# A change to a kernel

A Trainium2 kernel in raw Bass. Each change is traced through the code before it is run; then its result is given, and at the end why.

## The inputs

The reference program's inputs, by name, type and shape:

~~~text
L0_attn_x: float32 [16, 512, 256]
L0_attn_w_qkv: float32 [768, 256]
L0_attn_b_qkv: float32 [768]
L0_attn_w_proj: float32 [256, 256]
L0_attn_b_proj: float32 [256]
L0_attn_pos_independent: float32 [64, 2]
L0_ffn_kernel: bfloat16 [256, 256]
L0_ffn_input_scale: float32 [1]
L0_ffn_kernel_scale: float32 [1]
L0_ffn_bias: bfloat16 [256]
~~~

## The kernel

This version passes the check below. Parts that the changes do not touch are left out, as marked.

~~~python
import itertools
from contextlib import ExitStack
import numpy as np
import concourse.bass as bass
from concourse import mybir
P = 128
B, T, C = 16, 512, 256
H, HD = 16, 16
TT = T // P
CT = C // P
G = 4
HU = H // G
BASE = 2500
EPS = 1e-5
PAIRS = H // 2
ROWS = 4
EXTRA = 34
SLOTS = 12
CHUNKS = 12
ROW = G * SLOTS
WJ = [T - P * j for j in range(TT)]
LAST_SLOT = [3, 7, 11]
QUERY_TILES = [(3,)] * 4 + [(2,)] * 4 + [(1, 0)] * 4
V_AT = [(0, 1), (0, 5)]
T_AT = [(0, 7), (0, 7)]
QK_AT = [(0, 11), (1, 1), (1, 7), (2, 9)]
FF_AT = [(2, 7), (2, 7)]
PJ_AT = [(2, 11), (3, 7)]
PV_AT = [(1, 3), (2, 3), (3, 3), (0, 3)]
MT_AT = [(0, 5), (1, 5), (2, 5), (3, 5)]
V_OUT_AT = [(0, 3), (0, 6)]
XH_AT, XL_AT, XB_AT = [(0, 7), (0, 8)], [(0, 8), (0, 9)], [(0, 9), (0, 10)]
QK_LAG, PJ_LAG = 1, 1
OUT_AT = 3
AH_AT = [(2, 5), (2, 6)]
INVERT_AT, LAST_INVERT_AT = (0, 10), (3, 8)
STATS_AT, AGGR_AT, NORM_AT = [(2, 1), (2, 2), (2, 3), (2, 4)], (2, 5), [(3, 5), (3, 6), (3, 7), (3, 10)]
MAGIC_AT = [(3, 0), (3, 1), (3, 2)]
EARLY = 4
FIRST_UNIT = [[(1 + n // CHUNKS, n % CHUNKS) for n in range(EARLY + a, EARLY + e)]
              for a, e in [(2 * k, 2 * k + 2) for k in range(8)] + [(16 + k, 17 + k) for k in range(4)]]
FIRST_CHUNKS = [0, 1, 4, 5, 8, 9, 2, 3, 6, 7, 10, 11]
ORDER = [job for _, job in sorted([(at, (kind, i)) for kind, ats in (
    ("V", V_AT), ("T", T_AT), ("PV", PV_AT), ("QK", QK_AT), ("FF", FF_AT), ("PJ", PJ_AT), ("MT", MT_AT))
    for i, at in enumerate(ats)])]
assert len(ORDER) % 2 == 0
MISC_BANK = {job: n % 2 for n, job in enumerate(ORDER)}
MASKED = -1.0e30
LEAST = -3.0e38
Q_HI, K_HI = slice(0, 2), slice(0, 3, 2)
Q_LO, K_LO = 2, 1
# ... lines 52 to 58 left out
ALU = mybir.AluOpType
ACT = mybir.ActivationFunctionType
AX_X = mybir.AxisListType.X
def due(jobs, g, k, lag=0):
    return [i for i, (jg, jk) in enumerate(jobs) if SLOTS * jg + jk == SLOTS * g + k - lag]
# ... lines 64 to 71 left out
def build(nc, x, w_qkv, b_qkv, w_proj, b_proj, pos, ffn_w, s_in, s_k, ffn_b, feat_q, feat_k, out):
    with ExitStack() as ctx:
        def sb(name, shape, dt):
            return ctx.enter_context(nc.sbuf_tensor(name, shape, dt))
        def ps(name, shape):
            return ctx.enter_context(nc.psum_tensor(name, shape, F32))
        def sem(name):
            return ctx.enter_context(nc.semaphore(name))
        STK = sb("stacks", [P, PAIRS, 2, T], F32R)
        EXT = sb("low_features", [P, PAIRS // 2, 2, T], F32R)
        PROBS = sb("probs", [P, HU * (T + sum(WJ))], F32)
        X = sb("x_ring", [P, 4, TT, C], F32)
        XN = sb("xn", [P, TT, C], F32)
        XH = sb("xnT_hi", [P, CT, T], F32R)
        XL = sb("xnT_lo", [P, CT, T], F32R)
        QKP = sb("qk_parts", [P, 2, ROWS, 2, T], F32R)
        VA = sb("v_ones", [P, TT, H, HD, 2], F32)
        OT = sb("out_T", [P, T], F32)
        AS = sb("attn", [P, 2, CT, T], F32)
        DEN = sb("denominators", [P, T // 8], F32)
        RDEN = sb("denominators_inv", [P, T // 8], F32)
        AH = sb("attn_hi", [P, CT, T], F32R)
        AL = sb("attn_lo", [P, CT, T], F32R)
        XB = sb("xnT_bf16", [P, CT, T], BF16)
        QZ = sb("quant_work", [P, 2, CT, T], F32)
        QT, QM = QZ[:, 0], QZ[:, 1]
        QE = XN[:, :, :].rearrange("p t c -> p (t c)").rearrange("p (a n) -> p a n", n=T)
        XQ = sb("xq", [P, CT, T], BF16)
        Y1 = XB[:, :, :].rearrange("p a n -> p (a n)").rearrange("p (t c) -> p t c", c=C)
        MX = sb("row_max", [P, 2, HU, TT], F32)
        MXP = sb("row_max_parts", [P, 2, HU, 2, TT], F32R)
        MTS = sb("neg_max_T", [HU * 2 * TT, 2, P], F32R)
        ST6 = sb("bn_six", [P, TT, 6], F32)
        MV = sb("mean_var", [P, TT, 2], F32)
        VE = sb("var_eps", [P, TT], F32)
        RSTD = sb("rstd", [P, TT], F32)
        NH = sb("neg_half", [P, TT], F32)
        NM = sb("neg_mean", [P, TT], F32)
        NMR = sb("neg_mean_rstd", [P, TT], F32)
        WH = sb("w_qkvT_hi", [P, CT, 3 * C], F32R)
        WL = sb("w_qkvT_lo", [P, CT, 3 * C], F32R)
        PH = sb("w_projT_hi", [P, CT, C], F32R)
        PL = sb("w_projT_lo", [P, CT, C], F32R)
        KQ = sb("ffn_w_q", [P, CT, C], BF16)
        IDF = sb("ident_f32", [P, P], F32)
        CMQ = sb("causal_mask_q", [P, T], BF16)
        BQ = sb("b_qkv", [P, 6], F32)
        BP = sb("b_proj", [P, C], F32)
        BF = sb("b_ffn", [P, C], BF16)
        SC = sb("ffn_scales", [P, 5], F32)
        POS = sb("pos_col", [P, 1], F32)
        HEAD = sb("same_head", [P, P], F32)
        ROWC = sb("rows_of_head", [P, 4], F32)
        CSUM = sb("const_bias", [P, 2], F32)
        CPART = sb("const_bias_parts", [P, 5, 2], F32)
        CLO = sb("const_bias_hi", [P, 2], F32R)
        RB = QE
# ... lines 129 to 135 left out
        SB_ = [ps(f"score_{i}", [P, 512]) for i in "abc"]
        STB = [ps(f"scoreT_{i}", [P, 512]) for i in "abc"]
        MBS = [ps("misc_a", [P, 512]), ps("misc_b", [P, 512])]
        w_loaded = sem("qk_weights_loaded")
# ... lines 140 to 153 left out
        ident_steps = sem("identity_steps")
# ... lines 155 to 173 left out
        xb_ready = sem("xnT_bf16_written")
# ... lines 175 to 187 left out
        st_ready = sem("scoresT_in_psum")
        exp_done = sem("exp_done")
        mask_done = sem("probs_masked")
        pv_done = sem("pv_done")
# ... lines 192 to 199 left out
        ah_ready = sem("attn_hi_written")
        al_ready = sem("attn_lo_written")
        v_ready = sem("v_in_psum")
        va_ready = sem("v_written")
        qt_done = sem("quant_t_done")
        qz_done = sem("quant_over_done")
        qk_magic = sem("quant_guard_done")
# ... lines 207 to 229 left out
        def misc_of(kind, i):
            return MBS[MISC_BANK[kind, i]]
        def probs_slot(g, k):
            if k < 8:
                return probs(g, k // 4)[:, k % 4, :]
            o = 2 * HU * T + HU * WJ[1] + (WJ[2] + WJ[3]) * (k % 4)
            return PROBS[:, o:o + WJ[2] + WJ[3]]
        def rows_of(h):
            return slice(64 * (h % 2), 64 * (h % 2) + 64), h // 2
# ... lines 239 to 243 left out
        def send_max(eng, g):
            for h in range(HU):
                eng.dma_start(max_rows(g, h), MTS[2 * TT * h:2 * TT * h + 2 * TT, g % 2, :].bitcast(F32)) \
                    .then_inc(max_loaded[g], 16)
        def wait_alone(eng, always, *pairs):
            held = [(s, v if isinstance(v, int) else eng.compute_val(v)) for s, v in pairs]
            eng.wait_ge(*always)
            for s, v in held:
                eng.wait_ge(s, v)
        recips = nc.dram_tensor("recips", (H, T), F32, kind="Internal").ap()
        def attn_row(b):
            return AS[:, bass.ds(b % 2, 1), :, :].rearrange("p o a n -> p (o a) n")
        def x_slot(b):
            return X[:, bass.ds(b % 4, 1), :, :].rearrange("p o t c -> p (o t) c")
        block = ctx.enter_context(nc.Block())
        @block.sync
        def _(sp):
            def load_x(b):
                sp.dma_start(x_slot(b), x[bass.ds(b, 1), :, :].rearrange("o (t p) c -> p (o t) c", p=P)) \
                    .then_inc(x_loaded, 16)
            def load_stack(b, g):
                for u in (2 * g, 2 * g + 1):
                    r = 32 * (u % 4)
                    sp.dma_start(STK[:, u, :, :].bitcast(F32), QKP[r:r + 32, u // 4, :, :, :].bitcast(F32)) \
                        .then_inc(stack_loaded[g], 16)
            def load_max(b, g):
                sp.wait_ge(mts_ready, 4 * b + g + 1)
                send_max(sp, g)
            def regroup(b, g, early):
                if g == 0 and not early:
                    wait_alone(sp, (w_loaded, 16), (al_ready, b), (rc_ready, b), (ot_ready, 4 * b + g + 1))
                else:
                    sp.wait_ge(ot_ready, 4 * b + g + 1)
                r = 64 * (g % 2)
                sp.dma_start(attn_row(b)[r:r + HU * HD, g // 2, :], OT[0:P:2, :]).then_inc(ot_stored[g % 2], 16)
                sp.dma_start(DEN[32 * g:32 * g + 32, :], OT[1:P:2 * HD, :]).then_inc(den_loaded[g % 2], 16)
            def store_recips(b):
                wait_alone(sp, (w_loaded, 16), (rc_ready, b + 1), (rb_loaded, 32 * (b + 1)))
                sp.dma_start(recips.rearrange("h (e j) -> (h e) j", e=8), RDEN[:, :]).then_inc(rc_stored, 16)
            def spread_recips(b, last):
                if not last:
                    wait_alone(sp, (w_loaded, 16), (rc_stored, 16 * (b + 1)), (t_ready, 2 * (b + 3)))
                else:
                    sp.wait_ge(rc_stored, 16 * (b + 1))
                    sp.wait_ge(qm_done, 2 * B)
                for ct in range(CT):
                    src = recips[8 * ct:8 * ct + 8, :].unsqueeze(1).broadcast_to([8, HD, T])
                    sp.dma_start(RB[:, ct, :], src).then_inc(rb_loaded, 16)
# ... lines 292 to 337 left out
            def store_out(b):
                sp.wait_ge(out_ready, 2 * (b + 1))
                sp.dma_start(out[bass.ds(b - 1, 1), :, :].rearrange("o (t p) c -> p (o t) c", p=P),
                             x_slot(b + 3)).then_inc(out_stored, 16)
            def body(b, first, last, load):
                if first:
                    load_stack(b, 3)
                if load:
                    if not first:
                        sp.wait_ge(out_stored, 16 * b)
                    sp.wait_ge(x_loaded, 16 * (b + 2))
                    load_x(b + 2)
                if not first:
                    sp.wait_ge(st_ready, ROW * b)
                    load_stack(b, 3)
                    regroup(b - 1, 3, False)
                load_max(b, 1)
                if not first:
                    store_recips(b - 1)
                    spread_recips(b - 1, last)
                if not last:
                    wait_alone(sp, (w_loaded, 16), (st_ready, ROW * b + SLOTS),
                               (ql_ready, 4 * (b + 1) + 2))
                    load_stack(b + 1, 0)
                load_max(b, 2)
                regroup(b, 0, first)
                if not last:
                    sp.wait_ge(st_ready, ROW * b + 2 * SLOTS)
                    load_stack(b + 1, 1)
                load_max(b, 3)
                regroup(b, 1, first)
                if not last:
                    wait_alone(sp, (w_loaded, 16), (st_ready, ROW * b + 3 * SLOTS),
                               (ql_ready, 4 * (b + 1) + 4))
                    load_stack(b + 1, 2)
                    load_max(b + 1, 0)
                regroup(b, 2, first)
                if not first and not last:
                    store_out(b)
            body(0, True, False, True)
# ... lines 378 to 393 left out
        def _(pe):
            mm = nc.tensor.matmul
            bank_read = [None, None]
            def done(kind, i, b):
                return {"V": (va_ready, 2 * b + i + 1), "T": (xb_ready, 2 * b + i + 3),
                        "QK": (ql_ready, 4 * b + i + 5), "FF": (y1_ready, 2 * b + i + 1),
                        "PV": (ot_ready, 4 * b + (i + 1) % G), "PJ": (out_ready, 2 * b + i + 1), "MT": (mts_ready, 4 * b + i + 2)}[kind]
            def misc(kind, i, b):
                n = MISC_BANK[kind, i]
                if bank_read[n]:
                    pe.wait_ge(*bank_read[n])
                bank_read[n] = done(kind, i, b)
                return MBS[n]
# ... lines 407 to 412 left out
            def job_T(b, ct):
                if ct == 0:
                    pe.wait_ge(xn_ready, TT * (b + 1))
                bank = misc("T", ct, b - 1)
                for t in range(TT):
                    last = nc.tensor.transpose(bank[:, P * t:P * t + P], XN[:, t, P * ct:P * ct + P], IDF[:, :])
                last.then_inc(t_ready, 1)
            def job_QK(b, m):
                col = P * [0, 2, 1, 3][m]
                if m == 0:
                    pe.wait_ge(xl_ready, 2 * (b + 1))
                bank = misc("QK", m, b - 1)
                split3(bank[:, :], (lambda ct: WH[:, ct, col:col + P], lambda ct: WL[:, ct, col:col + P]),
                       (lambda ct: XH[:, ct, :], lambda ct: XL[:, ct, :]), T).then_inc(qk_ready, 1)
            def by_tokens(bank, i, ah, al, bh, bl):
                for t in (2 * i, 2 * i + 1):
                    o = bank[:, C * (t % 2):C * (t % 2) + C]
                    last = split3(o, (lambda ct: ah[:, ct, P * t:P * t + P], lambda ct: al[:, ct, P * t:P * t + P]),
                                  (bh, bl), C)
                return last
            def job_V(b, i):
                by_tokens(misc("V", i, b), i, XH, XL, lambda ct: WH[:, ct, 2 * C:3 * C], lambda ct: WL[:, ct, 2 * C:3 * C]) \
                    .then_inc(v_ready, 1)
            def job_PJ(b, i):
                if i == 0:
                    pe.wait_ge(al_ready, b + 2)
                by_tokens(misc("PJ", i, b + 1), i, AH, AL, lambda ct: PH[:, ct, :], lambda ct: PL[:, ct, :]).then_inc(pj_ready, 1)
            def job_FF(b, i):
                if i == 0:
                    pe.wait_ge(xq_ready, b + 1)
                    pe.wait_ge(kq_made, 1)
                bank = misc("FF", i, b)
                for t in (2 * i, 2 * i + 1):
                    for ct in range(CT):
                        last = mm(bank[:, C * (t % 2):C * (t % 2) + C], XQ[:, ct, P * t:P * t + P], KQ[:, ct, :],
                                  start=(ct == 0), stop=(ct == CT - 1))
                last.then_inc(ff_ready, 1)
            def job_MT(b, g):
                pe.wait_ge(mh_done, 4 * b + g + 1)
                bank = misc("MT", (g - 1) % G, b if g else b - 1)
                nc.tensor.transpose(bank[0:HU * 2 * TT, 0:P],
                                    MXP[:, g % 2, :, :, :].rearrange("p h i t -> p (h i t)").bitcast(F32),
                                    IDF[:, :]).then_inc(mt_ready, 1)
            def scores(b, g, c, n=None):
                early = n is not None
                n = CHUNKS * g + c if n is None else n
                rows, u = rows_of(HU * g + (c % 4 ^ 1))
                if c == 0 and not early:
                    pe.wait_ge(stack_loaded[g], 32 * (b + 1))
                if n >= 3 or not early:
                    pe.wait_ge(max_done, ROW * b + n - 2)
                o = 0
                for qt in QUERY_TILES[c]:
                    w = P * (qt + 1)
                    last = mm(SB_[n % 3][:, o:o + w], STK[rows, u, 0, P * qt:P * qt + P], STK[rows, u, 1, 0:w],
                              start=True, stop=True)
                    o += w
                    if qt == QUERY_TILES[c][-1]:
                        last.then_inc(s_ready, 1)
                    yield
# ... lines 473 to 495 left out
            def in_turn(*streams):
                streams = list(streams)
                while streams:
                    streams = [x for x in streams if next(x, streams) is not streams]
            def pv(b, g, first):
                if g == 0:
                    pe.wait_ge(va_ready, 2 * (b + 1))
                bank = misc("PV", g, b if g < 3 else b + 1)
                for j in range(TT):
                    pe.wait_ge(mask_done, 12 * b + 3 * g + min(j, 2) + 1)
                    for i in range(HU):
                        last = mm(bank[32 * i:32 * i + 32, P * j:T],
                                  VA[:, j, HU * g + i, :, :].rearrange("p d a -> p (d a)"),
                                  probs(g, j)[:, i, :], start=(j == 0), stop=(j == TT - 1))
                last.then_inc(pv_done, 1)
            pe.sem_inc(pj_ready, 2)
            def warm(n, bank):
                for _ in range(n):
                    mm(bank[:, :], CMQ[:, 0:P], CMQ[:, :], start=True, stop=True)
# ... lines 515 to 550 left out
                    last = mm(STB[0][:, 0:C], BQ[:, 4 + ct:5 + ct].broadcast_to([P, P]), w[:, ct, :].bitcast(F32),
                              start=(ct == 0 and i == 0), stop=(ct == CT - 1 and i == 1))
            last.then_inc(bp_ready, 1)
            warm(6, STB[2])
            pe.wait_ge(first_pair, 16)
            for n, c in enumerate(FIRST_CHUNKS):
                if n == CHUNKS // 2:
# ... lines 558 to 561 left out
                in_turn(scores(0, 1, c))
            pe.wait_ge(consts_made, 2)
            pe.wait_ge(bp_made, 1)
            def body(b, first, last):
                if not first:
                    for n in range(2):
                        job = [x for x in ORDER if MISC_BANK[x] == n][-1]
                        bank_read[n] = done(*job, b - 1)
                for g in range(G):
                    nb, ng = (b, g + 2) if g < 2 else (b + 1, g - 2)
                    ahead = not (last and g >= 2)
                    for k in range(SLOTS):
                        pb, pg = (b, g - 1) if g else (b - 1, 3)
                        if first and g == 0:
                            in_turn(scores_T(b, g, k, first), itertools.chain(*(scores(b, i, c) for i, c in FIRST_UNIT[k])))
                        elif ahead:
                            in_turn(scores_T(b, g, k, first), scores(nb, ng, k))
                        else:
                            in_turn(scores_T(b, g, k, first))
                        if due(MT_AT, g, k) and not (last and g == 3):
                            job_MT(*((b, g + 1) if g < 3 else (b + 1, 0)))
                        if (g, k) == PV_AT[pg] and not (first and g == 0):
                            pv(pb, pg, first)
                        for i in due(V_AT, g, k):
                            job_V(b, i)
                        if not last:
                            for i in due(T_AT, g, k):
                                job_T(b + 1, i)
                            for i in due(QK_AT, g, k):
                                job_QK(b + 1, i)
                        for i in due(FF_AT, g, k):
                            job_FF(b, i)
                        if not first:
                            for i in due(PJ_AT, g, k):
                                job_PJ(b - 1, i)
            body(0, True, False)
            for n in range(2):
                pe.wait_ge(*bank_read[n])
            with pe.Fori(1, B - 1) as b:
                body(b, False, False)
            body(B - 1, False, True)
            pv(B - 1, 3, False)
            banks = [STB[0], STB[1], SB_[0], SB_[1]]
            pe.wait_ge(exp_done, ROW * B)
            pe.wait_ge(al_ready, B + 1)
            for t in range(TT):
# ... lines 608 to 620 left out
        def _(act):
            A = nc.scalar.activation
            act.dma_start(fq_raw, feat_q).then_inc(feat_raw, 16)
            act.dma_start(fk_raw, feat_k).then_inc(feat_raw, 16)
            act.dma_start(POS[:, :], pos.rearrange("a b -> (a b)").rearrange("(p o) -> p o", o=1)) \
                .then_inc(feat_raw, 16)
            def V_evac(b, i, first):
                act.wait_ge(v_ready, 2 * b + i + 1)
                if i == 0 and not first:
                    act.wait_ge(pv_done, 4 * b)
                A(VA[:, 2 * i:2 * i + 2, :, :, 0], misc_of("V", i)[:, :].rearrange("p (t h d) -> p t h d", h=H, d=HD),
                  ACT.Copy).then_inc(va_ready, 1)
            def XH_evac(b, ct):
                act.wait_ge(t_ready, 2 * b + ct + 1)
                A(XH[:, ct, :], misc_of("T", ct)[:, :], ACT.Copy).then_inc(xh_ready, 1)
            def XB_evac(b, ct):
                act.wait_ge(xl_ready, 2 * b + ct + 1)
                A(XB[:, ct, :], misc_of("T", ct)[:, :], ACT.Copy).then_inc(xb_ready, 1)
            def QK_evac(b, m, first):
                act.wait_ge(qk_ready, 4 * b + m + 1)
                if not first:
                    for g in ((0, 1) if m < 2 else (2, 3)):
                        act.wait_ge(stack_loaded[g], 32 * b)
                bias = [0, 2, 1, 3][m]
                A(qk_part(m, 0), misc_of("QK", m)[:, :].unsqueeze(1).broadcast_to([P, 2, T]), ACT.Identity, bias=BQ[:, bias:bias + 1]).then_inc(qh_ready, 1)
            def max_T(b, g):
                act.wait_ge(mt_ready, 4 * b + g + 1)
                A(MTS[:, g % 2, :], misc_of("MT", (g - 1) % G)[0:HU * 2 * TT, 0:P], ACT.Copy, scale=-1.0).then_inc(mts_ready, 1)
            def normalise(b, t):
                if t == 0:
                    act.wait_ge(t_ready, 2 * b)
                    act.wait_ge(qm_done, 2 * b)
                wait_alone(act, (w_loaded, 16), (nmr_done, b + 1))
                A(XN[:, t, :], x_slot(b)[:, t, :], ACT.Identity, scale=RSTD[:, t:t + 1], bias=NMR[:, t:t + 1]) \
                    .then_inc(xn_ready, 1)
# ... lines 656 to 674 left out
            act.wait_ge(setup_T, 3)
            A(WH[:, :, 2 * C:3 * C], SB_[2][:, :].rearrange("p (a c) -> p a c", c=C), ACT.Copy).then_inc(setup_hi, 1)
            for ct in range(CT):
                act.wait_ge(setup_T, 4 + ct)
                A(PH[:, ct, :], STB[ct][:, 0:C], ACT.Copy).then_inc(setup_hi, 1)
            for m in (2, 3):
                QK_evac(0, m, True)
            max_T(0, 0)
            act.wait_ge(mts_ready, 1)
            send_max(act, 0)
            act.wait_ge(setup_step, 3)
            for t in range(TT):
                normalise(1, t)
            def out_T(b, g, skip_wait):
                act.wait_ge(pv_done, 4 * b + g + 1)
                if not skip_wait:
                    before = (g - 1) % 2, 16 * (2 * b + (g + 1) // 2)
                    act.wait_ge(ot_stored[before[0]], before[1])
                    act.wait_ge(den_loaded[before[0]], before[1])
                A(OT[:, :], misc_of("PV", g)[:, :], ACT.Copy).then_inc(ot_ready, 1)
            def attn_hi(b, ct):
                if ct == 0:
                    act.wait_ge(div_done, b + 1)
                    act.wait_ge(pj_ready, 2 * (b + 1))
                A(AH[:, ct, :], attn_row(b)[:, ct, :], ACT.Copy).then_inc(ah_ready, 1)
            def body(b, first, last, more):
                for g in range(G):
                    for k in range(SLOTS):
                        act.wait_ge(st_ready, ROW * b + SLOTS * g + k + 1)
                        if first and (g, k) == (0, 4):
                            for i in range(2):
                                act.wait_ge(feat_loaded[i], 64)
                        w = WJ[k // 4] if k < 8 else WJ[2] + WJ[3]
                        A(probs_slot(g, k), STB[(SLOTS * g + k) % 3][:, 0:w], ACT.Exp).then_inc(exp_done, 1)
                        for i in due(MT_AT, g, k):
                            if not (last and i == 3):
                                max_T(*((b, i + 1) if i < 3 else (b + 1, 0)))
                        pb, pg = (b, g - 1) if g else (b - 1, 3)
                        if not (first and g == 0):
                            if k == OUT_AT:
                                out_T(pb, pg, first and pg == 0)
                        for i in due(V_OUT_AT, g, k):
                            V_evac(b, i, first)
                        if not last:
                            for i in due(XH_AT, g, k):
                                XH_evac(b + 1, i)
                            for i in due(XB_AT, g, k):
                                if i == 0 and not first:
                                    act.wait_ge(xy_ready, b)
                                XB_evac(b + 1, i)
                            for i in due(QK_AT, g, k):
                                QK_evac(b + 1, i, False)
                        if more:
                            for t in due(NORM_AT, g, k):
                                normalise(b + 2, t)
                        if not first:
                            for ct in due(AH_AT, g, k):
                                attn_hi(b - 1, ct)
                        for i in due(FF_AT, g, k):
                            act.wait_ge(ff_ready, 2 * b + i + 1)
                            if i == 0 and not last:
                                act.wait_ge(qz_done, b + 2)
                            A(Y1[:, 2 * i:2 * i + 2, :], misc_of("FF", i)[:, :].rearrange("p (t c) -> p t c", c=C),
                              ACT.Identity, scale=SC[:, 3:4]).then_inc(y1_ready, 1)
# ... lines 739 to 749 left out
        def _(dve):
            V = nc.vector
# ... lines 752 to 762 left out
            def T_lo(b, ct):
                dve.wait_ge(xh_ready, 2 * b + ct + 1)
                V.tensor_tensor(XL[:, ct, :], misc_of("T", ct)[:, :], XH[:, ct, :].bitcast(F32), ALU.subtract) \
                    .then_inc(xl_ready, 1)
            def QK_lo(b, m):
                bias = [0, 2, 1, 3][m]
                dve.wait_ge(qh_ready, 4 * b + m + 1)
                V.scalar_tensor_tensor(out=qk_part(m, 1), in0=misc_of("QK", m)[:, :], scalar=BQ[:, bias:bias + 1],
                                       in1=qk_part(m, 0)[:, 0, :].bitcast(F32), op0=ALU.add, op1=ALU.subtract) \
                    .then_inc(ql_ready, 1)
# ... lines 773 to 785 left out
            def max_lo(b, g):
                dve.wait_ge(mx_hi, 4 * b + g + 1)
                V.tensor_tensor(MXP[:, g % 2, :, 1, :], MX[:, g % 2, :, :], MXP[:, g % 2, :, 0, :].bitcast(F32),
                                ALU.subtract).then_inc(mh_done, 1)
            def invert(b):
                for i in range(2):
                    dve.wait_ge(den_loaded[i], 32 * (b + 1))
                V.reciprocal(RDEN[:, :], DEN[:, :]).then_inc(rc_ready, 1)
            def result(b, i):
                dve.wait_ge(pj_ready, 2 * b + i + 3)
                dve.wait_ge(xy_ready, b + 1)
                xs = x_slot(b + 4)[:, 2 * i:2 * i + 2, :]
                V.tensor_tensor(xs, misc_of("PJ", i)[:, :].rearrange("p (t c) -> p t c", c=C), xs, ALU.add) \
                    .then_inc(out_ready, 1)
# ... lines 800 to 875 left out
            def body(b, first, last, more):
                for g in range(G):
                    nb, ng = (b, g + 2) if g < 2 else (b + 1, g - 2)
                    ahead = not (last and g >= 2)
                    for k in range(SLOTS):
                        if first and g == 0:
                            for i, c in FIRST_UNIT[k]:
                                chunk_max(b, i, c)
                        elif ahead:
                            chunk_max(nb, ng, k)
                        if not (last and g == 3):
                            unit = (b, g + 1) if g < 3 else (b + 1, 0)
                            start = EARLY if first and g == 0 else 0
                            if k == start:
                                max_hi(*unit)
                            if k == start + 1:
                                max_lo(*unit)
                        if not last:
                            for i in due(XL_AT, g, k):
                                T_lo(b + 1, i)
                            for i in due(QK_AT, g, k, QK_LAG):
                                QK_lo(b + 1, i)
                        if not first:
                            for i in due(PJ_AT, g, k, PJ_LAG):
                                result(b - 1, i)
                        if (g, k) == INVERT_AT and not first:
                            invert(b - 1)
                        if last and (g, k) == LAST_INVERT_AT:
                            dve.wait_ge(den_loaded[0], 32 * B)
                            dve.wait_ge(den_loaded[1], 32 * B - 16)
                            V.reciprocal(RDEN[0:96, :], DEN[0:96, :]).then_inc(rc_ready, 1)
                        if more:
                            for t in due(STATS_AT, g, k):
                                stats(b + 2, t)
                            if (g, k) == AGGR_AT:
                                aggregate(b + 2)
                        if not last:
                            for part in due(MAGIC_AT, g, k):
                                quant_magic(b + 1, part)
# ... lines 915 to 937 left out
        def _(pool):
            GP = nc.gpsimd
            def rstd(b):
                if isinstance(b, int) and b == 0:
                    pool.wait_ge(mv_done, 4)
                else:
                    wait_alone(pool, (ident_steps, 3), (mv_done, 4 * b + 4), (nmr_done, b))
                GP.tensor_scalar(VE[:, :], MV[:, :, 1], 1.0, EPS, ALU.mult, ALU.add).then_inc(ve_done, 1)
                pool.wait_ge(ve_done, b + 1)
                GP.tensor_tensor(RSTD[:, :], VE[:, :], NH[:, :], ALU.pow).then_inc(rstd_done, 1)
                GP.tensor_scalar(NM[:, :], MV[:, :, 0], -1.0, 0.0, ALU.mult, ALU.add).then_inc(nm_done, 1)
                pool.wait_ge(nm_done, b + 1)
                pool.wait_ge(rstd_done, b + 1)
                GP.tensor_tensor(NMR[:, :], NM[:, :], RSTD[:, :], ALU.mult).then_inc(nmr_done, 1)
            def quant_scale(b):
                if isinstance(b, int) and b == 0:
                    pool.wait_ge(xb_ready, 2)
                else:
                    wait_alone(pool, (ident_steps, 3), (xb_ready, 2 * (b + 1)), (xq_ready, b))
                GP.tensor_scalar(QT, XB[:, :, :], SC[:, 2:3], 1.0, ALU.mult, ALU.mult).then_inc(qt_done, 1)
                GP.tensor_scalar(QM, XB[:, :, :], SC[:, 2:3], E4_OVER, ALU.mult, ALU.mult).then_inc(qz_done, 1)
                wait_alone(pool, (ident_steps, 3), (qz_done, b + 1))
                GP.tensor_scalar(QM, QM, 0.0, E4_MAGIC, ALU.mult, ALU.add).then_inc(qk_magic, 1)
            def quant_round(b):
                pool.wait_ge(qm_done, 2 * (b + 1))
                GP.tensor_tensor(QT, QT, QM, ALU.add).then_inc(qr_done, 1)
            def quant_write(b):
                pool.wait_ge(qr_done, b + 1)
                pool.wait_ge(ff_ready, 2 * b)
                GP.tensor_tensor(XQ[:, :, :], QT, QM, ALU.subtract).then_inc(xq_ready, 1)
            def mask(b, g, i):
                wait_alone(pool, (ident_steps, 3), (exp_done, ROW * b + SLOTS * g + LAST_SLOT[i] + 1))
                for j in ((0,), (1,), (2, 3))[i]:
                    d = probs(g, j)[:, :, 0:P]
                    last = GP.affine_select(out=d, in_=d, compare_op=ALU.is_ge, fill=0.0, base=0,
                                            pattern=[[0, HU], [1, P]], channel_multiplier=-1)
                last.then_inc(mask_done, 1)
            def ffn_bias(b):
                pool.wait_ge(y1_ready, 2 * (b + 1))
                GP.tensor_tensor(Y1[:, :, :], Y1[:, :, :], BF[:, :].unsqueeze(1).broadcast_to([P, TT, C]),
                                 ALU.add).then_inc(y2_ready, 1)
            def add_ffn(b):
                pool.wait_ge(y2_ready, b + 1)
                pool.wait_ge(xp_ready, b + 1)
                xs = x_slot(b + 4)
                GP.tensor_tensor(xs, xs, Y1[:, :, :], ALU.add).then_inc(xy_ready, 1)
            def add_bias(b):
                pool.wait_ge(xn_ready, TT * (b + 1))
                pool.wait_ge(bp_made, 1)
                xs = x_slot(b)
                GP.tensor_tensor(xs, xs, BP[:, :].unsqueeze(1).broadcast_to([P, TT, C]), ALU.add) \
                    .then_inc(xp_ready, 1)
            def divide(b):
                at = attn_row(b)
                wait_alone(pool, (ident_steps, 3), (rb_loaded, 32 * (b + 2)), (ot_stored[0], 32 * (b + 1)),
                           (ot_stored[1], 32 * (b + 1)))
                GP.tensor_tensor(at, at, RB, ALU.mult).then_inc(div_done, 1)
            def attn_parts(b):
                at = attn_row(b)
                wait_alone(pool, (ident_steps, 3), (ah_ready, 2 * (b + 1)))
                GP.tensor_tensor(AL[:, :, :], at, AH[:, :, :].bitcast(F32), ALU.subtract) \
                    .then_inc(al_ready, 1)
            def const_rows():
                def row(d, n):
                    return ROWC[:, d:d + 1].broadcast_to([P, n])
# ... lines 1003 to 1042 left out
            pool.wait_ge(kq_step, 5)
            GP.tensor_tensor(kt, kt, km, ALU.add).then_inc(kq_step, 1)
            pool.wait_ge(kq_step, 6)
            GP.tensor_tensor(KQ[:, :, :].rearrange("p a c -> p (a c)"), kt, km, ALU.subtract).then_inc(kq_made, 1)
            pool.wait_ge(kq_made, 1)
            quant_scale(0)
            rstd(1)
            quant_round(0)
            quant_write(0)
            def body(b, first, last, more):
                for g in range(G):
                    if g == 0 and not first:
                        ffn_bias(b - 1)
                        add_ffn(b - 1)
                    if g == 1 and not last:
                        quant_scale(b + 1)
                    if g == 3 and not last:
                        quant_round(b + 1)
                    if g == 3 and more:
                        rstd(b + 2)
                    mask(b, g, 0)
                    if g == 1:
                        add_bias(b)
                    if g == 3 and not last:
                        quant_write(b + 1)
                    if g == 2 and not first:
                        attn_parts(b - 1)
                    for i in (1, 2):
                        mask(b, g, i)
                    if g == 1 and not first:
                        divide(b - 1)
            body(0, True, False, True)
            with pool.Fori(1, B - 2) as b:
                body(b, False, False, True)
            body(B - 2, False, False, False)
            body(B - 1, False, True, False)
            ffn_bias(B - 1)
            add_ffn(B - 1)
    return nc
_INS = ["L0_attn_x", "L0_attn_w_qkv", "L0_attn_b_qkv", "L0_attn_w_proj", "L0_attn_b_proj",
        "L0_attn_pos_independent", "L0_ffn_kernel", "L0_ffn_input_scale", "L0_ffn_kernel_scale", "L0_ffn_bias"]
def kernel(**inputs):
# ... lines 1085 to 1090 left out
    def give(name, a):
        arrays[name] = a
        args.append(nc.dram_tensor(name, a.shape, _mybir.dt.from_np(a.dtype), kind="ExternalInput").ap())
# ... lines 1094 to 1097 left out
    args.append(nc.dram_tensor("out", (B, T, C), F32, kind="ExternalOutput").ap())
# ... lines 1099 to 1102 left out
~~~

## The check

Each version is built for the chip and then run in the instruction-level simulator with its race detector on. The run must end, and the outputs must be finite and agree with the reference within bounds. A version can fail by a data race, a semaphore race, a deadlock, NaN or inf, wrong values, a read of memory that it has not written, or a refusal by the build. The simulator fills memory that was never written with NaN and refuses most reads of bytes that still belong to an earlier tile. The race detector takes semaphore waits and drains, with what follows from them, as order. Queue order serves between TensorE's matmuls and transposes, except in the row-tile case below; on another engine it does not order a compute instruction's write after an earlier compute instruction's read, whatever the distance. It also counts as data races, when nothing orders them, two engines on one PSUM bank and 32-partition quadrant, reads included; two matmuls from different row tiles of one tiling mode into one bank and quadrant; and two Pool instructions in which different Q7 cores both read or both write the same 16 partitions, the cores being counted from each operand's start partition. A wait on an engine's compute instruction covers its earlier compute instructions. Most reads of SBUF or PSUM bytes last written under another tensor's name are refused, padding included.

## Change 1, to the kernel above

~~~diff
--- before.py
+++ after.py
@@ -21,27 +21,33 @@
 WJ = [T - P * j for j in range(TT)]
 LAST_SLOT = [3, 7, 11]
 QUERY_TILES = [(3,)] * 4 + [(2,)] * 4 + [(1, 0)] * 4
-V_AT = [(0, 1), (0, 5)]
-T_AT = [(0, 7), (0, 7)]
-QK_AT = [(0, 11), (1, 1), (1, 7), (2, 9)]
-FF_AT = [(2, 7), (2, 7)]
-PJ_AT = [(2, 11), (3, 7)]
 PV_AT = [(1, 3), (2, 3), (3, 3), (0, 3)]
 MT_AT = [(0, 5), (1, 5), (2, 5), (3, 5)]
-V_OUT_AT = [(0, 3), (0, 6)]
-XH_AT, XL_AT, XB_AT = [(0, 7), (0, 8)], [(0, 8), (0, 9)], [(0, 9), (0, 10)]
-QK_LAG, PJ_LAG = 1, 1
-OUT_AT = 3
-AH_AT = [(2, 5), (2, 6)]
+QK_AT = [(0, 7), (0, 9), (1, 7), (1, 11)]
+V_AT = [(2, 1), (2, 11)]
+FF_AT = [(2, 7), (2, 7)]
+PJ_AT = [(3, 1), (3, 7)]
+T_AT, FIRST_T_AT = (3, 9), (0, 1)
+OUT_AT = 4
+MT_OUT_AT = [(0, 6), (1, 6), (2, 6), (3, 6)]
+QK_HI_AT, QK_LO_AT = [(0, 8), (0, 10), (1, 8), (2, 0)], [(0, 9), (0, 11), (1, 9), (2, 1)]
+V_OUT_AT = [(2, 2), (3, 0)]
+AH_AT = [(2, 7), (2, 8)]
+FF_OUT_AT = [(2, 9), (2, 10)]
+RESULT_AT = [(3, 2), (3, 8)]
+NORM_AT = [(3, 2), (3, 3), (3, 3), (3, 6)]
+XH_AT, FIRST_XH_AT = [(3, 10), (3, 11)], [(0, 2), (0, 3)]
+XL_AT, FIRST_XL_AT = [(0, 0), (0, 1)], [(0, 3), (0, 4)]
+XB_AT, FIRST_XB_AT = [(0, 2), (0, 3)], [(0, 4), (0, 5)]
 INVERT_AT, LAST_INVERT_AT = (0, 10), (3, 8)
-STATS_AT, AGGR_AT, NORM_AT = [(2, 1), (2, 2), (2, 3), (2, 4)], (2, 5), [(3, 5), (3, 6), (3, 7), (3, 10)]
-MAGIC_AT = [(3, 0), (3, 1), (3, 2)]
+STATS_AT, AGGR_AT = [(1, 5), (1, 6), (1, 7), (1, 8)], (1, 10)
+MAGIC_AT = [(2, 7), (2, 8), (2, 9)]
 EARLY = 4
 FIRST_UNIT = [[(1 + n // CHUNKS, n % CHUNKS) for n in range(EARLY + a, EARLY + e)]
               for a, e in [(2 * k, 2 * k + 2) for k in range(8)] + [(16 + k, 17 + k) for k in range(4)]]
 FIRST_CHUNKS = [0, 1, 4, 5, 8, 9, 2, 3, 6, 7, 10, 11]
 ORDER = [job for _, job in sorted([(at, (kind, i)) for kind, ats in (
-    ("V", V_AT), ("T", T_AT), ("PV", PV_AT), ("QK", QK_AT), ("FF", FF_AT), ("PJ", PJ_AT), ("MT", MT_AT))
+    ("V", V_AT), ("T", [T_AT, T_AT]), ("PV", PV_AT), ("QK", QK_AT), ("FF", FF_AT), ("PJ", PJ_AT), ("MT", MT_AT))
     for i, at in enumerate(ats)])]
 assert len(ORDER) % 2 == 0
 MISC_BANK = {job: n % 2 for n, job in enumerate(ORDER)}
@@ -86,6 +92,7 @@
         XL = sb("xnT_lo", [P, CT, T], F32R)
         QKP = sb("qk_parts", [P, 2, ROWS, 2, T], F32R)
         VA = sb("v_ones", [P, TT, H, HD, 2], F32)
+        VS = sb("v_rows", [P, TT, C], F32)
         OT = sb("out_T", [P, T], F32)
         AS = sb("attn", [P, 2, CT, T], F32)
         DEN = sb("denominators", [P, T // 8], F32)
@@ -200,7 +207,8 @@
         ah_ready = sem("attn_hi_written")
         al_ready = sem("attn_lo_written")
         v_ready = sem("v_in_psum")
-        va_ready = sem("v_written")
+        vs_ready = sem("v_rows_written")
+        va_ready = sem("v_beside_ones")
         qt_done = sem("quant_t_done")
         qz_done = sem("quant_over_done")
         qk_magic = sem("quant_guard_done")
@@ -340,38 +348,39 @@
                 sp.dma_start(out[bass.ds(b - 1, 1), :, :].rearrange("o (t p) c -> p (o t) c", p=P),
                              x_slot(b + 3)).then_inc(out_stored, 16)
             def body(b, first, last, load):
-                if first:
-                    load_stack(b, 3)
+                if not first:
+                    sp.wait_ge(st_ready, ROW * b)
+                load_stack(b, 3)
+                if not first:
+                    regroup(b - 1, 3, False)
+                load_max(b, 1)
                 if load:
                     if not first:
                         sp.wait_ge(out_stored, 16 * b)
                     sp.wait_ge(x_loaded, 16 * (b + 2))
                     load_x(b + 2)
-                if not first:
-                    sp.wait_ge(st_ready, ROW * b)
-                    load_stack(b, 3)
-                    regroup(b - 1, 3, False)
-                load_max(b, 1)
-                if not first:
-                    store_recips(b - 1)
-                    spread_recips(b - 1, last)
                 if not last:
                     wait_alone(sp, (w_loaded, 16), (st_ready, ROW * b + SLOTS),
                                (ql_ready, 4 * (b + 1) + 2))
                     load_stack(b + 1, 0)
+                if not first:
+                    store_recips(b - 1)
+                regroup(b, 0, first)
                 load_max(b, 2)
-                regroup(b, 0, first)
+                if not first:
+                    spread_recips(b - 1, last)
                 if not last:
-                    sp.wait_ge(st_ready, ROW * b + 2 * SLOTS)
+                    wait_alone(sp, (w_loaded, 16), (st_ready, ROW * b + 2 * SLOTS))
                     load_stack(b + 1, 1)
+                regroup(b, 1, first)
                 load_max(b, 3)
-                regroup(b, 1, first)
                 if not last:
                     wait_alone(sp, (w_loaded, 16), (st_ready, ROW * b + 3 * SLOTS),
                                (ql_ready, 4 * (b + 1) + 4))
                     load_stack(b + 1, 2)
+                regroup(b, 2, first)
+                if not last:
                     load_max(b + 1, 0)
-                regroup(b, 2, first)
                 if not first and not last:
                     store_out(b)
             body(0, True, False, True)
@@ -395,7 +404,7 @@
             mm = nc.tensor.matmul
             bank_read = [None, None]
             def done(kind, i, b):
-                return {"V": (va_ready, 2 * b + i + 1), "T": (xb_ready, 2 * b + i + 3),
+                return {"V": (vs_ready, 2 * b + i + 3), "T": (xb_ready, 2 * b + i + 5),
                         "QK": (ql_ready, 4 * b + i + 5), "FF": (y1_ready, 2 * b + i + 1),
                         "PV": (ot_ready, 4 * b + (i + 1) % G), "PJ": (out_ready, 2 * b + i + 1), "MT": (mts_ready, 4 * b + i + 2)}[kind]
             def misc(kind, i, b):
@@ -413,7 +422,7 @@
             def job_T(b, ct):
                 if ct == 0:
                     pe.wait_ge(xn_ready, TT * (b + 1))
-                bank = misc("T", ct, b - 1)
+                bank = misc("T", ct, b - 2)
                 for t in range(TT):
                     last = nc.tensor.transpose(bank[:, P * t:P * t + P], XN[:, t, P * ct:P * ct + P], IDF[:, :])
                 last.then_inc(t_ready, 1)
@@ -431,7 +440,7 @@
                                   (bh, bl), C)
                 return last
             def job_V(b, i):
-                by_tokens(misc("V", i, b), i, XH, XL, lambda ct: WH[:, ct, 2 * C:3 * C], lambda ct: WL[:, ct, 2 * C:3 * C]) \
+                by_tokens(misc("V", i, b - 1), i, XH, XL, lambda ct: WH[:, ct, 2 * C:3 * C], lambda ct: WL[:, ct, 2 * C:3 * C]) \
                     .then_inc(v_ready, 1)
             def job_PJ(b, i):
                 if i == 0:
@@ -499,7 +508,7 @@
                     streams = [x for x in streams if next(x, streams) is not streams]
             def pv(b, g, first):
                 if g == 0:
-                    pe.wait_ge(va_ready, 2 * (b + 1))
+                    pe.wait_ge(va_ready, b + 1)
                 bank = misc("PV", g, b if g < 3 else b + 1)
                 for j in range(TT):
                     pe.wait_ge(mask_done, 12 * b + 3 * g + min(j, 2) + 1)
@@ -551,7 +560,8 @@
                     last = mm(STB[0][:, 0:C], BQ[:, 4 + ct:5 + ct].broadcast_to([P, P]), w[:, ct, :].bitcast(F32),
                               start=(ct == 0 and i == 0), stop=(ct == CT - 1 and i == 1))
             last.then_inc(bp_ready, 1)
-            warm(6, STB[2])
+            for i in range(2):
+                job_V(0, i)
             pe.wait_ge(first_pair, 16)
             for n, c in enumerate(FIRST_CHUNKS):
                 if n == CHUNKS // 2:
@@ -562,8 +572,8 @@
                 in_turn(scores(0, 1, c))
             pe.wait_ge(consts_made, 2)
             pe.wait_ge(bp_made, 1)
-            def body(b, first, last):
-                if not first:
+            def body(b, first, last, more):
+                if not first and not last:
                     for n in range(2):
                         job = [x for x in ORDER if MISC_BANK[x] == n][-1]
                         bank_read[n] = done(*job, b - 1)
@@ -582,24 +592,29 @@
                             job_MT(*((b, g + 1) if g < 3 else (b + 1, 0)))
                         if (g, k) == PV_AT[pg] and not (first and g == 0):
                             pv(pb, pg, first)
-                        for i in due(V_AT, g, k):
-                            job_V(b, i)
+                        if (g, k) == FIRST_T_AT and first:
+                            for i in range(CT):
+                                job_T(1, i)
                         if not last:
-                            for i in due(T_AT, g, k):
-                                job_T(b + 1, i)
                             for i in due(QK_AT, g, k):
                                 job_QK(b + 1, i)
+                            for i in due(V_AT, g, k):
+                                job_V(b + 1, i)
                         for i in due(FF_AT, g, k):
                             job_FF(b, i)
                         if not first:
                             for i in due(PJ_AT, g, k):
                                 job_PJ(b - 1, i)
-            body(0, True, False)
+                        if (g, k) == T_AT and more:
+                            for i in range(CT):
+                                job_T(b + 2, i)
+            body(0, True, False, True)
             for n in range(2):
                 pe.wait_ge(*bank_read[n])
-            with pe.Fori(1, B - 1) as b:
-                body(b, False, False)
-            body(B - 1, False, True)
+            with pe.Fori(1, B - 2) as b:
+                body(b, False, False, True)
+            body(B - 2, False, False, False)
+            body(B - 1, False, True, False)
             pv(B - 1, 3, False)
             banks = [STB[0], STB[1], SB_[0], SB_[1]]
             pe.wait_ge(exp_done, ROW * B)
@@ -624,12 +639,11 @@
             act.dma_start(fk_raw, feat_k).then_inc(feat_raw, 16)
             act.dma_start(POS[:, :], pos.rearrange("a b -> (a b)").rearrange("(p o) -> p o", o=1)) \
                 .then_inc(feat_raw, 16)
-            def V_evac(b, i, first):
+            def V_evac(b, i):
                 act.wait_ge(v_ready, 2 * b + i + 1)
-                if i == 0 and not first:
-                    act.wait_ge(pv_done, 4 * b)
-                A(VA[:, 2 * i:2 * i + 2, :, :, 0], misc_of("V", i)[:, :].rearrange("p (t h d) -> p t h d", h=H, d=HD),
-                  ACT.Copy).then_inc(va_ready, 1)
+                if i == 0 and not (isinstance(b, int) and b == 0):
+                    act.wait_ge(va_ready, b)
+                A(VS[:, 2 * i:2 * i + 2, :], misc_of("V", i)[:, :].rearrange("p (t c) -> p t c", c=C), ACT.Copy).then_inc(vs_ready, 1)
             def XH_evac(b, ct):
                 act.wait_ge(t_ready, 2 * b + ct + 1)
                 A(XH[:, ct, :], misc_of("T", ct)[:, :], ACT.Copy).then_inc(xh_ready, 1)
@@ -679,6 +693,8 @@
                 A(PH[:, ct, :], STB[ct][:, 0:C], ACT.Copy).then_inc(setup_hi, 1)
             for m in (2, 3):
                 QK_evac(0, m, True)
+            for i in range(2):
+                V_evac(0, i)
             max_T(0, 0)
             act.wait_ge(mts_ready, 1)
             send_max(act, 0)
@@ -700,37 +716,38 @@
             def body(b, first, last, more):
                 for g in range(G):
                     for k in range(SLOTS):
+                        pb, pg = (b, g - 1) if g else (b - 1, 3)
+                        if k == OUT_AT and not (first and g == 0):
+                            out_T(pb, pg, first and pg == 0)
                         act.wait_ge(st_ready, ROW * b + SLOTS * g + k + 1)
                         if first and (g, k) == (0, 4):
                             for i in range(2):
                                 act.wait_ge(feat_loaded[i], 64)
                         w = WJ[k // 4] if k < 8 else WJ[2] + WJ[3]
                         A(probs_slot(g, k), STB[(SLOTS * g + k) % 3][:, 0:w], ACT.Exp).then_inc(exp_done, 1)
-                        for i in due(MT_AT, g, k):
+                        for i in due(MT_OUT_AT, g, k):
                             if not (last and i == 3):
                                 max_T(*((b, i + 1) if i < 3 else (b + 1, 0)))
-                        pb, pg = (b, g - 1) if g else (b - 1, 3)
-                        if not (first and g == 0):
-                            if k == OUT_AT:
-                                out_T(pb, pg, first and pg == 0)
-                        for i in due(V_OUT_AT, g, k):
-                            V_evac(b, i, first)
                         if not last:
-                            for i in due(XH_AT, g, k):
-                                XH_evac(b + 1, i)
-                            for i in due(XB_AT, g, k):
+                            for i in due(FIRST_XH_AT if first else [], g, k):
+                                XH_evac(1, i)
+                            for i in due(FIRST_XB_AT if first else XB_AT, g, k):
                                 if i == 0 and not first:
                                     act.wait_ge(xy_ready, b)
                                 XB_evac(b + 1, i)
-                            for i in due(QK_AT, g, k):
+                            for i in due(QK_HI_AT, g, k):
                                 QK_evac(b + 1, i, False)
+                            for i in due(V_OUT_AT, g, k):
+                                V_evac(b + 1, i)
                         if more:
                             for t in due(NORM_AT, g, k):
                                 normalise(b + 2, t)
+                            for i in due(XH_AT, g, k):
+                                XH_evac(b + 2, i)
                         if not first:
                             for ct in due(AH_AT, g, k):
                                 attn_hi(b - 1, ct)
-                        for i in due(FF_AT, g, k):
+                        for i in due(FF_OUT_AT, g, k):
                             act.wait_ge(ff_ready, 2 * b + i + 1)
                             if i == 0 and not last:
                                 act.wait_ge(qz_done, b + 2)
@@ -891,12 +908,12 @@
                             if k == start + 1:
                                 max_lo(*unit)
                         if not last:
-                            for i in due(XL_AT, g, k):
+                            for i in due(FIRST_XL_AT if first else XL_AT, g, k):
                                 T_lo(b + 1, i)
-                            for i in due(QK_AT, g, k, QK_LAG):
+                            for i in due(QK_LO_AT, g, k):
                                 QK_lo(b + 1, i)
                         if not first:
-                            for i in due(PJ_AT, g, k, PJ_LAG):
+                            for i in due(RESULT_AT, g, k):
                                 result(b - 1, i)
                         if (g, k) == INVERT_AT and not first:
                             invert(b - 1)
@@ -987,6 +1004,13 @@
                 xs = x_slot(b)
                 GP.tensor_tensor(xs, xs, BP[:, :].unsqueeze(1).broadcast_to([P, TT, C]), ALU.add) \
                     .then_inc(xp_ready, 1)
+            def v_beside_ones(b, first):
+                if first:
+                    pool.wait_ge(vs_ready, 2)
+                else:
+                    wait_alone(pool, (ident_steps, 3), (vs_ready, 2 * (b + 1)), (pv_done, 4 * b))
+                GP.tensor_scalar(VA[:, :, :, :, 0].rearrange("p t h d -> p (t h d)"), VS[:, :, :].rearrange("p t c -> p (t c)"),
+                                 1.0, 0.0, ALU.mult, ALU.add).then_inc(va_ready, 1)
             def divide(b):
                 at = attn_row(b)
                 wait_alone(pool, (ident_steps, 3), (rb_loaded, 32 * (b + 2)), (ot_stored[0], 32 * (b + 1)),
@@ -1047,28 +1071,28 @@
             pool.wait_ge(kq_made, 1)
             quant_scale(0)
             rstd(1)
-            quant_round(0)
-            quant_write(0)
             def body(b, first, last, more):
                 for g in range(G):
-                    if g == 0 and not first:
-                        ffn_bias(b - 1)
-                        add_ffn(b - 1)
+                    if g == 0:
+                        quant_round(b)
                     if g == 1 and not last:
                         quant_scale(b + 1)
-                    if g == 3 and not last:
-                        quant_round(b + 1)
-                    if g == 3 and more:
+                    if g == 2 and more:
                         rstd(b + 2)
+                    if g == 3:
+                        ffn_bias(b)
                     mask(b, g, 0)
-                    if g == 1:
-                        add_bias(b)
-                    if g == 3 and not last:
-                        quant_write(b + 1)
+                    if g == 0:
+                        quant_write(b)
+                        v_beside_ones(b, first)
                     if g == 2 and not first:
                         attn_parts(b - 1)
-                    for i in (1, 2):
-                        mask(b, g, i)
+                    if g == 3:
+                        add_ffn(b)
+                    mask(b, g, 1)
+                    if g == 2:
+                        add_bias(b)
+                    mask(b, g, 2)
                     if g == 1 and not first:
                         divide(b - 1)
             body(0, True, False, True)
@@ -1076,8 +1100,6 @@
                 body(b, False, False, True)
             body(B - 2, False, False, False)
             body(B - 1, False, True, False)
-            ffn_bias(B - 1)
-            add_ffn(B - 1)
     return nc
 _INS = ["L0_attn_x", "L0_attn_w_qkv", "L0_attn_b_qkv", "L0_attn_w_proj", "L0_attn_b_proj",
         "L0_attn_pos_independent", "L0_ffn_kernel", "L0_ffn_input_scale", "L0_ffn_kernel_scale", "L0_ffn_bias"]
~~~

### Trace

1. The diff, hunk by hunk:
- Tables: new job slots. `T_AT` is a single slot (3,9), with `FIRST_T_AT` (0,1). V and QK move, and separate evacuation tables are added.
- `ORDER`/`MISC_BANK`: T is entered twice at (3,9), so every job's bank is recomputed.
- SBUF `VS`, semaphore `vs_ready`; `va_ready` now counts Pool copies.
- SP body: loads, regroups and reciprocal DMAs are reordered.
- PE `done`, `job_T`, `job_V`: new counts and batch offsets.
- PE setup: `job_V(0, i)` replaces `warm(6, STB[2])`.
- PE body: V is done for b+1, T for b+2, with `more` added; the loop becomes `Fori(1, B - 2)` plus an explicit B-2.
- ACT: `V_evac` writes `VS`; evacuations move; `out_T` precedes the exp.
- DVE: new slots. Pool: `v_beside_ones` is added; quant, FFN and bias work is reordered.

2. Banks. Sorted, `ORDER` is PV3, MT0, QK0, QK1, PV0, MT1, QK2, QK3, V0, PV1, MT2, FF0, FF1, V1, PJ0, PV2, MT3, PJ1, T0, T1. That is 20 jobs, so the even assert holds. Bank 0 holds PV3, QK0, PV0, QK2, V0, MT2, FF1, PJ0, MT3, T0. Bank 1 holds MT0, QK1, MT1, QK3, PV1, FF0, V1, PV2, PJ1, T1. The last job on each bank is now a transpose.

3. Do the `done` offsets match? `job_T(b)` uses `misc("T", ct, b - 2)`, giving `xb_ready` 2(b-2)+ct+5 = 2b+ct+1, which is the count after `XB_evac(b, ct)`. `job_V(b)` gives 2(b-1)+i+3 = 2b+i+1 on `vs_ready`, matching `V_evac`. Both are consistent.

4. Space. Large tensors in bytes per partition: STK 32768, EXT 16384, PROBS 28672, X 16384, XN/XH/XL 12288, QKP 32768, VA 8192, VS 4096, OT 2048, AS 8192, DEN and RDEN 512, AH/AL 8192, XB 2048, QZ 8192, XQ 2048. These make 182784. Adding MX/MXP/MTS 1408, the small statistics 208, WH/WL 12288, PH/PL 4096, KQ 1024, IDF 512, CMQ 1024, BQ 24, BP 1024, BF 512, SC/POS 24, HEAD 512 and about 72 more gives about 205512. The Trainium skill's SBUF page gives about 208 KiB usable on trn2, which is 212992. The printed tensors fit; lines 129 to 135 are left out.

5. Is the new Pool copy legal? `VA[:, :, :, :, 0]` merges t, h, d to one step of 2 elements, and `VS` is dense; both are SBUF fp32, so Pool does not touch PSUM. `VS` is written by `V_evac`; Pool waits `vs_ready` 2 (first) or 2(b+1). `VA` overwrite waits `pv_done` 4b. `pv` waits `va_ready` b+1. The next `V_evac` waits `va_ready` b. This path closes.

6. Body 0 on PE, first slots. After setup, bank 0 was last used by MT(0,0) (index 3) or V0, bank 1 by V1. At (0,1) `job_T(1, 0)` and `job_T(1, 1)` run. ACT evacuates XH at (0,2),(0,3), DVE XL at (0,3),(0,4), ACT XB at (0,4),(0,5). MT0 at (0,5) needs `xb_ready` 4; PE has issued `scores_T` for slot 5 by then, so ACT can reach (0,5). No stall forms here.

7. Does early `XB_evac(1)` overwrite XB while `quant_scale(0)` reads it? ACT passed `normalise(1, 0)`, with `act.wait_ge(qm_done, 2 * b)` at 2. `quant_magic` is left out, but the visible chain suggests it follows `qk_magic`. That part rests partly on unseen lines, and no finding is taken from it.

8. Body 0, later slots. V0 at (2,1) is evacuated at (2,2), before MT2 at (2,5) needs bank 0. FF0 and FF1 at (2,7) are evacuated at (2,9),(2,10); V1 at (2,11) waits `y1_ready` 1. PV2 at (3,3) waits V1's evacuation at (3,0). T at (3,9) waits `xn_ready` 12, raised by `normalise(2, t)` at (3,2) to (3,6). Bank 0 was MT3, evacuated at (3,6); bank 1 was PV2, evacuated at (3,4). `job_T(2, 0)` and `job_T(2, 1)` therefore issue.

9. What is left in `bank_read` after body 0? `job_T(2, ct)` calls `misc("T", ct, 0)`, storing `(xb_ready, 5)` and `(xb_ready, 6)`. No job follows (3,9). The unchanged lines after `body(0, True, False, True)` are then `for n in range(2): pe.wait_ge(*bank_read[n])`. PE thus waits there for `xb_ready` 5 and 6, before any instruction of the `Fori`.

10. Who raises `xb_ready` to 5? Batch 0 gives 2 in setup, which agrees with `pool.wait_ge(xb_ready, 2)` in `quant_scale(0)`. ACT body 0 runs `XB_evac(b + 1, i)` with b = 0, giving 4. `XB_evac(2, 0)` is in ACT body 1 at (0,2). Body 0 does run `XH_evac(2, i)` at (3,10),(3,11), but that raises `xh_ready` only.

11. Can ACT reach body 1 (0,2) while PE stands? At slots (0,0) to (0,2) ACT first executes `act.wait_ge(st_ready, ROW * b + SLOTS * g + k + 1)`: 49 at (0,0), and 51 at (0,2). `scores_T` is left out, but its calls are printed: `scores_T(b, g, k, first)`, one per slot, 48 in body 0, with b, g, k matching the exp that waits. The count 51 belongs to `scores_T(1, 0, 2, ...)`, called only inside the loop body after PE's wait. DVE's `T_lo(2, i)` at (0,0),(0,1) would raise `xl_ready`, but ACT does not get to use it. PE waits for ACT, and ACT waits for PE.

12. Would the same wait have been harmless earlier? In the passing tables the last jobs in `ORDER` by bank were PJ1 at (3,7) and MT3 at (3,5). PJ is skipped in body 0, so the left-over entries were MT3 and an older job such as PV2, evacuated within body 0. The move of T to the row's end, two batches ahead, is what makes the wait unsatisfiable.

13. Remaining places. In the loop the T entries are awaited by PV3 at (0,3) and MT0 at (0,5), after `scores_T` of slots 0 to 3, with XB at (0,2),(0,3); that closes. Body B-1 keeps the Python `bank_read` of body B-2, where T is skipped: MT3 and PJ1, both correct. SP in body 0: `regroup(0, 0)` waits `ot_ready` 1 from (1,4), and `load_max(0, 2)` follows with no cycle. RB shares XN: `spread_recips` waits `t_ready` 2(b+3) with its own b, the transposes of the batch normalised last.

14. Weighing. The offsets, space and new Pool copy hold on the printed lines, and no earlier fault was established in setup or body 0. The PE wait of step 9 is met on every schedule: `xb_ready` stops at 4 and `st_ready` at 48. The forecast is a deadlock at the boundary between body 0 and the loop.

Verdict before the run: it deadlocks (chance of passing: 4 in 100).

### Result

The version deadlocked.

~~~text
DeadlockException: Deadlock detected!
simulate(): machine quiescent with 9 timeline(s) still parked — deadlock:
  Core 0: PE waits for ACT, ACT waits for PE.
  The program has branches, so an instruction said to be still to come may never run.
  Core 0: PE is stuck at I-1040 (EventSemaphore, just after kernel.py:476): xnT_bf16_written (Sem136) is 4 and must be >= 5. ACT I-2849 (Activation, kernel.py:652) would add 1, but comes 6 instructions after I-2832, where ACT is stuck; 3 more instructions would add to it.
  Core 0: ACT is stuck at I-2832 (Activation, kernel.py:727): scoresT_in_psum (Sem156) is 48 and must be >= 49. PE I-1064 (Matmult, kernel.py:500) would add 1, but comes 9 instructions after I-1040, where PE is stuck; 143 more instructions would add to it.
  Core 0: DVE is stuck at I-3894 (CustomDveAnt, kernel.py:797): scores_in_psum (Sem150) is 72 and must be >= 73. PE I-1063 (Matmult, kernel.py:476) would add 1, but comes 8 instructions after I-1040, where PE is stuck; 119 more instructions would add to it.
  Core 0: PL is stuck at I-4799 (TensorScalarAffineSelect, kernel.py:989): exp_done (Sem157) is 48 and must be >= 52. ACT I-2832 (Activation, kernel.py:727) would add 1, but ACT is stuck at it; 143 more instructions would add to it.
  Core 0: SP 
~~~

## Trying a fix

Steps 9 to 11 found it: PE I-1040 is the wait left after body 0, `xnT_bf16_written` 4 against 5; ACT I-2832 needs `scoresT_in_psum` 49. The loop's own `done(*job, b - 1)` repeats both counts where the banks are reused, so the early wait can go.

~~~diff
--- before.py
+++ after.py
@@ -610,6 +610,4 @@
                                 job_T(b + 2, i)
             body(0, True, False, True)
-            for n in range(2):
-                pe.wait_ge(*bank_read[n])
             with pe.Fori(1, B - 2) as b:
                 body(b, False, False, True)
~~~

At b = 1 the loop's entries are `xb_ready` 5 and 6, awaited by `pv` at (0,3) and `job_MT` at (0,5), after the scores that let ACT reach `XB_evac`. Older uses of both banks were awaited by `job_T(2, ct)`. Body B-2 resets the entries to concrete counts. No space or count changes. The risk is a second fault in the loop or the last two bodies, which never ran, or in left-out waits; the printed counts close there. Chance of passing: 86 in 100.

The patched version passed the check.

The run confirms that the cycle is gone and that no second fault shows in the simulator; the patched version was not run on a chip. The patch cures the fault and gives up nothing of the change: the later bank waits stay. One forecast phrase is false: "the loop or the last two bodies, which never ran". ACT, DVE and Pool stood inside the loop's first body; PE had not entered it.

## Why change 1 failed

The rule is in the code: a wait must not depend on work behind it. PE's wait at the boundary counted an evacuation that lies in ACT's next body, behind scores that PE issues only after that wait. Before the change these lines were protected because the leftovers, MT3 and PV2, were both evacuated within body 0. On a chip the kernel would be expected to hang too, since these are the program's own waits; it was not run there.

The trace in hindsight. The forecast was right, with the real cause, and steps 9 to 11 decided it. The message does not get as far as the wait for 6. One slip is in step 11: "would raise `xl_ready`". DVE runs `chunk_max(1, 2, 0)` first and is parked there at `scores_in_psum` 72, wanting 73, so `T_lo(2, 0)` is not reached. Recounting the bank order, the `done` offsets and the 205512 bytes bears them out. Step 7 rested on `quant_magic` and steps 6, 8 and 11 partly on `scores_T`, which are left out. The patched version settles what steps 4 and 7 left open, and bears out steps 5 and 13, for this check, since it differs only by the two deleted lines.

To carry over. When jobs or their evacuations move in a software-pipelined row, recompute which waits are left pending at the boundary between the peeled body and the loop. Check that no increment they need lies behind work that comes after the wait, on this engine or another.
